# A change to a kernel

A Trainium2 kernel in raw Bass. Each change is traced through the code before it is run; then its result is given, and at the end why.

## The inputs

From the reference program:

~~~python
kernel_name = 'mk_hybrid_d2_jaxref_r8_2f08df'
~~~

The reference program's inputs, by name, type and shape:

~~~text
L0_attn_a_hidden_states: float32 [1, 1024, 256]
L0_attn_a_Wq: float32 [256, 256]
L0_attn_a_bq: float32 [256]
L0_attn_a_Wk: float32 [256, 256]
L0_attn_a_bk: float32 [256]
L0_attn_a_Wv: float32 [256, 256]
L0_attn_a_bv: float32 [256]
L0_attn_a_Wo: float32 [256, 256]
L0_attn_a_bo: float32 [256]
L0_attn_a_truth_gate: float32 [1]
L0_attn_a_balance_gate: float32 [1]
L0_attn_a_order_gate: float32 [1]
L0_attn_a_justice_gate: float32 [1]
L0_attn_a_harmony_gate: float32 [1]
L0_attn_b_Wq: float32 [256, 192]
L0_attn_b_Wk: float32 [256, 192]
L0_attn_b_Wv: float32 [256, 384]
L0_attn_b_Wa: float32 [256, 6]
L0_attn_b_Wb: float32 [256, 6]
L0_attn_b_Wg: float32 [256, 384]
L0_attn_b_Wo: float32 [384, 256]
L0_attn_b_conv_wq: float32 [192, 4]
L0_attn_b_conv_wk: float32 [192, 4]
L0_attn_b_conv_wv: float32 [384, 4]
L0_attn_b_A_log: float32 [6]
L0_attn_b_dt_bias: float32 [6]
L0_attn_b_norm_weight: float32 [64]
L0_ffn_W_up: float32 [1024, 256]
L0_ffn_W_gate: float32 [1024, 256]
L0_ffn_W_down: float32 [256, 1024]
L1_attn_a_key: float32 [2, 256, 256]
L1_attn_a_value: float32 [2, 256, 256]
L1_attn_a_Wqkv: float32 [768, 256]
L1_attn_a_Wproj: float32 [256, 256]
L1_attn_a_bproj: float32 [256]
L1_attn_b_Wqd: float32 [256, 64]
L1_attn_b_Wqu: float32 [64, 256]
L1_attn_b_Wqr: float32 [64, 1024]
L1_attn_b_Wkvd: float32 [256, 64]
L1_attn_b_Wku: float32 [64, 256]
L1_attn_b_Wvu: float32 [64, 256]
L1_attn_b_Wkr: float32 [256, 64]
L1_attn_b_Wo: float32 [256, 256]
L1_ffn_gate_w: float32 [8, 256]
L1_ffn_w_up: float32 [704, 256]
L1_ffn_w_gate: float32 [704, 256]
L1_ffn_w_down: float32 [256, 704]
L1_ffn_up_A: float32 [8, 16, 256]
L1_ffn_up_B: float32 [8, 704, 16]
L1_ffn_gate_A: float32 [8, 16, 256]
L1_ffn_gate_B: float32 [8, 704, 16]
L1_ffn_down_A: float32 [8, 16, 704]
L1_ffn_down_B: float32 [8, 256, 16]
~~~

## The kernel

This version passes the check below. Parts that the changes do not touch are left out, as marked.

~~~python
from contextlib import ExitStack
import numpy as np
import concourse.bass as bass
from concourse import mybir
F32 = mybir.dt.float32
BF16 = mybir.dt.bfloat16
U32 = mybir.dt.uint32
ALU = mybir.AluOpType
ACT = mybir.ActivationFunctionType
AX = mybir.AxisListType
P = 128
S = 1024
D = 256
NT = S // P
KT = D // P
HALF = 512
NH2 = S // HALF
HEADS = 16
# ... lines 19 to 21 left out
class Core:
    def __init__(self, nc, ctx):
        self.nc, self.ctx, self.n, self.sems = nc, ctx, 0, []
        self.X = self.sb("x_tokens", [P, NT, D], F32)
        self.XNT = self.sb("xn_features", [P, KT, S], F32)
        self.ident = self.sb("identity", [P, P], F32)
        self.ones = self.sb("ones_row", [1, P], F32)
        self.ones_sq = self.sb("ones_square", [P, P], F32)
        self.stats = self.sb("bn_stats", [P, NT, 6], F32)
        self.mv = self.sb("mean_var", [P, NT, 2], F32)
        self.std, self.rstd = self.sb("std", [P, NT], F32), self.sb("rstd", [P, NT], F32)
        self.shift = self.sb("minus_mean_rstd", [P, NT], F32)
        self.eps = self.sb("norm_eps", [P, 1], F32)
        self.arena = self.sb("arena", [P, ARENA], F32)
        self.next_sems, self.retired = [], []
        self.stored = nc.alloc_semaphore("stored")
        self.psum = self.ps("psum", [P, 8, HALF], F32)
# ... lines 39 to 41 left out
    def ps(self, name, shape, dt):
        return self.ctx.enter_context(self.nc.psum_tensor(name, shape, dt))
    def sem(self, name):
        self.n += 1
        self.sems.append(self.nc.alloc_semaphore(f"{name}_{self.n}"))
        return self.sems[-1]
# ... lines 48 to 52 left out
        self.retired += self.sems
        self.sems, self.next_sems = self.next_sems, []
    def clear_retired(self):
        self.nc.clear_and_free_semaphores(self.retired)
# ... lines 57 to 69 stand in the diff
        dve.wait_ge(self.summed, 2 * p + 2)
        for i in (2 * p, 2 * p + 1):
            dve.bn_aggr(self.core.mv[:, i, :], self.core.stats[:, i, :]).then_inc(self.mv_done, 1)
    def inverse(self, dve, p):
        core, two, t = self.core, slice(2 * p, 2 * p + 2), 2 * p + 1
# ... lines 75 to 79 left out
        dve.tensor_scalar(self.xn[:, t, :], core.X[:, t, :], core.mv[:, t, 0:1], core.rstd[:, t:t + 1],
                          ALU.subtract, ALU.mult).then_inc(self.xn_odd, 1)
    def dve(self, dve, t):
        self.stats(dve, t)
        if t % 2:
            self.moments(dve, t // 2)
        elif t:
# ... lines 87 to 92 stand in the diff
        if t:
            dve.wait_ge(added, t)
            self.stats(dve, t - 1)
        if t >= 4 and t % 2 == 0:
            self.inverse(dve, t // 2 - 2)
# ... lines 98 to 116 stand in the diff
            if p:
                take(p - 1)
        take(self.PAIRS - 1)
# ... lines 120 to 133 stand in the diff
                      start=True, stop=True)
    def pe_behind(self, pe, t):
        behind = t - self.behind - 1
        if behind >= 0 and behind % 2 == 0:
# ... lines 138 to 155 stand in the diff
            def _(sp):
                for p in range(Norm.PAIRS):
                    sp.dma_start(X[:, 2 * p:2 * p + 2, :], x_dram[2 * p * P:(2 * p + 2) * P, :].rearrange(
                        "(t p) d -> p t d", p=P)).then_inc(x_loaded[p], 16)
                gates.load_rows(sp)
# ... lines 161 to 177 left out
            def _(pe):
# ... lines 179 to 181 left out
                for p in range(Norm.PAIRS):
                    norm.pe(pe, p)
                    if p == 2:
                        pe.wait_ge(norm.taken, 2)
# ... lines 186 to 189 left out
            def _(pool):
                pool.memset(core.eps[:], LN_EPS).then_inc(made, 1)
                pool.memset(ident[:], 0.0).then_inc(zeroed, 1)
# ... lines 193 to 201 left out
class Ternary:
    HEADS_EACH, FROM = HEADS // 3, 1
    def __init__(self, core, sources, scope):
        self.core, self.sources = core, sources
        self.scale = core.sb("ternary_scales", [P, 3], F32, scope)
        self.ups = core.sb("w_up_signs", [P, KT, DE], BF16, scope)
        self.gates = core.sb("w_gate_signs", [P, KT, DE], BF16, scope)
        self.downs = core.sb("w_down_signs", [P, NE, D], BF16, scope)
    def begin(self, scope):
        core, n = self.core, KT * DE // SLICES
# ... lines 212 to 216 left out
        self.half = core.sb("half_scales", [P, 2], F32, scope)
# ... lines 218 to 228 left out
    def act(self, act, n):
        h, c = n // NT, n % NT
        i, j = h // self.HEADS_EACH, 2 * (h % self.HEADS_EACH - self.FROM) + c // 4
        if i < 3 and c % 4 == 1 and 0 <= j < SLICES:
            if j == 0:
                act.wait_ge(self.loaded[i], 16)
            if i + j:
                act.wait_ge(self.summed, SLICES * i + j)
            act.activation(self.magnitudes[:], self.raw[:, j, :], ACT.Abs,
                           accum_out=self.sums[:, j:j + 1]).then_inc(self.summed, 1)
# ... lines 239 to 265 left out
def ternary_ffn(nc, core, tag, weights, loads, early=None):
    scale, ups, gates, downs = weights.scale, weights.ups, weights.gates, weights.downs
    X, XNT, psum = core.X, core.XNT, core.psum
    sem = lambda n: core.sem(tag + n)
    x_high, x_rest, x_mid, x_low = (sem("_x_" + n) for n in ("high", "rest", "middle", "low"))
    h_high, h_rest, h_mid, h_low = (sem("_h_" + n) for n in ("high", "rest", "middle", "low"))
    proj, act_done, hid, down, added = (sem(n) for n in ("_projected", "_silu", "_hidden", "_down", "_added"))
    x_high_last = sem("_x_high_of_last_features")
    with ExitStack() as tmp:
# ... lines 275 to 280 left out
        norm = Norm(core, tag, tmp, early=early)
        cols = lambda half: slice(half * HALF, (half + 1) * HALF)
        units = [(e, half) for half in range(NH2) for e in range(NE)]
        with nc.Block() as block:
# ... lines 285 to 291 left out
            def _(pe):
                for _ in range(2):
                    pe.matmul(psum[:, 7, :], core.ident[:], XNT[:, 0, 0:HALF], start=True, stop=True)
                for u, (e, half) in enumerate(units):
# ... lines 296 to 298 left out
                    def product(j, part):
                        w = (ups, gates)[j]
                        for k in range(KT):
                            last = pe.matmul(psum[:, 2 * b + j, :], w[:, k, e * P:(e + 1) * P],
                                             XP[:, part, k, cols(half)],
                                             start=(part == 0 and k == 0), stop=(part == 2 and k == KT - 1))
                        if part == 2:
                            last.then_inc(proj, 1)
# ... lines 307 to 332 left out
            def _(act):
# ... lines 334 to 338 left out
                for u in range(len(units) + 2):
# ... lines 340 to 349 left out
                    if u >= 2:
                        e, half = units[u - 2]
                        act.wait_ge(h_rest, u - 1)
                        act.activation(HP[:, 1, e, cols(half)], hr[:, u % 2, :], ACT.Copy).then_inc(h_mid, 1)
                norm.act(act)
            @block.vector
            def _(dve):
                for half in range(NH2):
                    dve.tensor_copy(XP[:, 0, 1, cols(half)], XNT[:, 1, cols(half)]).then_inc(x_high_last, 1)
# ... lines 359 to 366 left out
                for u in range(len(units) + 2):
                    if u < len(units):
                        dve.wait_ge(proj, 2 * u + 2)
# ... lines 370 to 387 left out
                for t in range(NT):
                    dve.wait_ge(down, t + 1)
                    dve.scalar_tensor_tensor(X[:, t, :], psum[:, 4 + t % 4, 0:D], scale[:, 2:3], X[:, t, :],
                                             ALU.mult, ALU.add).then_inc(added, 1)
                    dve.wait_ge(added, t + 1)
                    norm.dve(dve, t)
VW = 32
LEAD = 14
# ... lines 396 to 402 stand in the diff
    CHUNKS = HEADS * NT
    RING, RB, PVB = 3, 4, 7
    end = lambda qt: (qt + 1) * P if causal else S
    pieces = lambda qt: [(a, min(a + HALF, end(qt))) for a in range(0, end(qt), HALF)]
    count = [len(pieces(qt)) for qt in range(NT)]
    TURN_AT = LEAD - 5
    ring = [("rope", h, half) for h in (rope.FIRST if rope else ()) for half in range(NH2)]
    for m in range(LEAD - NT * HEADS, LEAD + NT * HEADS):
# ... lines 411 to 413 left out
        if rope and m in rope.BETWEEN:
            ring += [("rope", rope.BETWEEN[m], half) for half in range(NH2)]
        if m == TURN_AT:
            ring.append(("turn", 0))
        if n >= 0 and n % NT == 3:
            ring.append(("turn", n // NT + 1))
        if rope and n >= 0 and n % NT == rope.AT and n // NT + rope.AHEAD < HEADS:
            ring += [("rope", n // NT + rope.AHEAD, half) for half in range(NH2)]
    ring.append(("turn", HEADS + 1))
    in_ring = {item: i for i, item in enumerate(ring)}
# ... lines 424 to 429 stand in the diff
    by_group = lambda a: a.rearrange(f"p ({tile_of[1:-1]} n) -> p g b n", b=2, n=P)
    def values_of(c, g):
        return (sum(4 * b + g < c for b in range(2)), 2) if causal else (0, 2)
    with ExitStack() as tmp:
        sb = lambda n, shape, dt=F32: core.sb(n, shape, dt, tmp)
# ... lines 435 to 445 left out
        ring_in, ring_out = sem("ring_filled"), sem("ring_taken")
# ... lines 447 to 449 left out
        with nc.Block() as block:
            if prep:
                @block.gpsimd
                def _(pool):
# ... lines 454 to 459 stand in the diff
                            pool.wait_ge(e_done, n + 1)
                            own = pr[:, n % PB, c * P:(c + 1) * P]
                            pool.affine_select(out=own, in_=own, compare_op=ALU.is_ge, fill=0.0, base=0,
                                               pattern=[[1, P]], channel_multiplier=-1).then_inc(masked, 1)
                            h, half = n // NT + rope.AHEAD, c - rope.AT
                            if h < HEADS and 0 <= half < NH2:
                                pool.wait_ge(ring_out, rope_place(h, half) + 1)
                                rope.pool(pool, h, half, s_ready)
            @block.tensor
            def _(pe):
# ... lines 470 to 473 left out
                def max_scores(m):
                    h, qt = m // NT, m % NT
                    if qt == 0 and head_loads:
                        head_loads.wait_max(pe, h)
                    for i, (a, b) in enumerate(pieces(qt)):
                        n = place(m, i)
                        if n >= RING:
                            pe.wait_ge(ring_out, n - RING + 1)
# ... lines 482 to 489 left out
                def turn(h):
                    n = turn_place(h)
                    o = psum[:, RB + n % RING, :]
                    pe.wait_ge(ring_out, n - RING + 1)
                    if h < HEADS:
                        pe.wait_ge(m_done, h + 1)
                        last = pe.transpose(o[0:NT, 2 * P:3 * P], nm[:, h % 2, :], ident[:])
                    if h >= 2:
                        pe.wait_ge(o_kept, h - 1)
                        for b in range(2):
                            last = pe.transpose(o[:, b * P:(b + 1) * P], oT[:, h % 2, b * P:(b + 1) * P], ident[:])
                    last.then_inc(ring_in, 1)
# ... lines 502 to 530 left out
                def rope_in(h):
                    n = rope_place(h, NH2 - 1)
                    if n >= RING:
                        pe.wait_ge(ring_out, n - RING + 1)
# ... lines 535 to 551 left out
                for n in range(CHUNKS):
# ... lines 553 to 555 left out
                    if n % NT == 3:
                        turn(n // NT + 1)
                    if rope and n % NT == rope.AT and n // NT + rope.AHEAD < HEADS:
                        rope_in(n // NT + rope.AHEAD)
                    if n >= LAG:
# ... lines 561 to 567 stand in the diff
                    h, qt = m // NT, m % NT
                    for i, (a, b) in enumerate(pieces(qt)):
                        n = place(m, i)
                        o = psum[:, RB + n % RING, :]
# ... lines 572 to 579 left out
                        last.then_inc(ring_out, 1)
                    if qt == NT - 1:
                        dve.wait_ge(ring_out, n + 1)
                        if h >= 2:
                            dve.wait_ge(ring_in, turn_place(h - 2) + 1)
                        dve.tensor_reduce(nm[:, h % 2, :], mx[:, h % 2, :, :], AX.X, ALU.max, negate=True
                                          ).then_inc(m_done, 1)
                def turned(h):
# ... lines 588 to 602 left out
                    last.then_inc(ring_out, 1)
# ... lines 604 to 607 left out
                def roped(h):
                    for half in range(NH2):
                        dve.wait_ge(ring_in, rope_place(h, half) + 1)
                        rope.dve(dve, h, half, rope_bank(h, half)).then_inc(ring_out, 1)
# ... lines 612 to 617 left out
                for m in range(LEAD):
# ... lines 619 to 621 left out
                    if m == TURN_AT:
                        turned(0)
                for n in range(CHUNKS):
                    if n + LEAD < CHUNKS:
                        row_max(n + LEAD)
                    if n % NT == 3:
                        turned(n // NT + 1)
# ... lines 629 to 634 stand in the diff
                    head_loads.first(sp)
                for h in range(HEADS):
                    if aside:
                        aside.load(sp, h)
                    sp.wait_ge(ring_out, turn_place(h) + 1)
# ... lines 640 to 645 stand in the diff
                    act.wait_ge(pv_ready, (h + 1) * NT)
                    if h >= 2:
                        act.wait_ge(ring_in, turn_place(h) + 1)
                    act.activation(oT[:, h % 2, :], psum[:, PVB, 0:D], ACT.Copy).then_inc(o_kept, 1)
                def move_rope(h):
                    for half in range(NH2):
                        act.wait_ge(ring_out, rope_place(h, half) + 1)
# ... lines 653 to 660 left out
                for n in range(CHUNKS):
# ... lines 662 to 664 left out
                    if rope and n >= NT and c == 0 and n // NT - 1 + rope.AHEAD < HEADS:
                        move_rope(n // NT - 1 + rope.AHEAD)
# ... lines 667 to 669 left out
                    act.activation(pr[:, n % PB, q_from(c):],
                                   psum[:, 2 * (n % 2):2 * (n % 2) + 2, :].rearrange("p a n -> p (a n)")[:, q_from(c):],
                                   ACT.Exp, **exp_kw).then_inc(e_done, 1)
# ... lines 673 to 678 stand in the diff
KROWS = SHIFT_ROW + 1
STACK_SEMS = 4
QK_ORDER = (2, 0, 3, 1)
PARTS_ARENA = 4 * 3 * S // 2
class Gates:
    def __init__(self, core, d):
        self.core, self.d = core, d
        self.rows = core.sb("positions_and_biases", [P, NT + 3 * KT], F32)
        self.pos, self.bqk = self.rows[:, 0:NT], self.rows[:, NT:NT + 2 * KT].rearrange("p (w k) -> p w k", w=2)
        self.bv = self.rows[:, NT + 2 * KT:]
        self.two = core.sb("sigmoids", [1, 2], F32)
        self.g, self.factor = core.sb("gates", [P, 2], F32), core.sb("key_factor", [P, NT], F32)
        self.score_scale = core.sb("score_scale", [P, 1], F32)
        self.loaded, self.rows_in, self.squashed, self.steps, self.all_rows, self.scaled, self.exp_done = (
            core.sem("gates_" + n) for n in ("loaded", "rows_loaded", "exp", "sigmoid", "on_all_rows", "scales", "factor"))
    def load(self, eng):
        eng.dma_start(self.two[:], self.d["gates"].rearrange("(a n) -> a n", a=1)).then_inc(self.loaded, 16)
# ... lines 696 to 700 left out
    def sigmoid(self, dve):
        dve.wait_ge(self.squashed, 1)
        dve.tensor_scalar(self.two[:], self.two[:], 1.0, None, ALU.add).then_inc(self.steps, 1)
# ... lines 704 to 708 left out
    def scales(self, dve):
# ... lines 710 to 713 left out
        dve.tensor_scalar(esc[:], g[:, 0:1], -0.1 / HD ** 0.5, 1.0 / HD ** 0.5, ALU.mult, ALU.add).then_inc(self.scaled, 1)
# ... lines 715 to 723 left out
def attention16_early(sem, core, tag, wq_d, wk_d):
    wq, wk = (core.arena[:, a:a + KT * D].rearrange("p (k n) -> p k n", k=KT)
              for a in (PARTS_ARENA, PARTS_ARENA + KT * D))
    loaded, ready = sem(f"{tag}_wq_wk_loaded"), sem(f"{tag}_qk_projected")
# ... lines 728 to 736 left out
    def early(pe, half):
# ... lines 738 to 740 left out
def attention16(nc, core, tag, early, wv_d, wo_d, bo_d, gates, next_loads, aside=None, next_early=None):
    X, XNT, psum, ident = core.X, core.XNT, core.psum, core.ident
    sem = lambda n: core.sem(f"{tag}_{n}")
    wq, wk, first_loaded, _, _, project, qk_ready = early
    with ExitStack() as tmp:
        sb = lambda n, shape, dt=F32: core.sb(n, shape, dt, tmp)
        O = sb("attended", [P, NT, D])
        wo = sb("wo", [P, KT, D])
        with ExitStack() as tmp2:
# ... lines 750 to 755 left out
            full = sb2("qk_full", [P, 2, S])
            parts = core.arena[:, 0:PARTS_ARENA].bitcast(BF16).rearrange("p (u a n) -> p u a n", u=4, a=3)
            rest = sb2("qk_rest", [P, 2, S])
# ... lines 759 to 761 left out
            stacked = [sem(f"stacked_{i}") for i in range(STACK_SEMS)]
            v_ready, v_done, bias_in = sem("v_projected"), sem("v_kept"), sem("bias_added")
# ... lines 764 to 775 left out
            class Prep:
                @staticmethod
                def bank(n, half):
                    return psum[:, 2 * n + half, :]
                @staticmethod
                def pe(pe):
                    pe.wait_ge(first_loaded, 32)
                    project(pe, 1, 0)
                    for n in range(2):
                        project(pe, n, 1)
                    for half in range(NH2):
                        project(pe, 2, half)
                    project(pe, 3, 0)
                    pe.wait_ge(loaded, 48)
# ... lines 790 to 860 left out
                def dve(dve):
                    for half in range(NH2):
                        for n in range(2):
                            j = NH2 * half + n
                            dve.wait_ge(hi, j + 1)
                            if gates is None:
                                by, op = scale_of(n), ALU.mult
                            else:
                                by, op = bias_of(n), ALU.add
                            dve.scalar_tensor_tensor(rest[:, n, cols(half)], Prep.bank(n, half), by,
                                                     parts[:, ORDER[n], 0, cols(half)], op, ALU.subtract).then_inc(r1, 1)
                            dve.wait_ge(mid, j + 1)
                            dve.tensor_tensor(parts[:, ORDER[n], 2, cols(half)], rest[:, n, cols(half)],
                                              parts[:, ORDER[n], 1, cols(half)], ALU.subtract).then_inc(lo, 1)
                @staticmethod
                def pool(pool):
# ... lines 877 to 895 left out
                    for t in range(NT):
                        pool.tensor_tensor(X[:, t, :], X[:, t, :], bo[:], ALU.add).then_inc(bias_in, 1)
            class Stacks:
                @staticmethod
                def stack(sp, h):
                    f, rows = h // 8, slice((h % 8) * HD, (h % 8 + 1) * HD)
                    n = 2 * f
                    if h >= STACK_SEMS:
                        sp.wait_ge(stacked[h % STACK_SEMS], 96 * (h // STACK_SEMS))
                    copies = lambda o, u, part, r, k: sp.dma_start(
                        o[r, h, :], parts[rows, u, part:part + 1, :].broadcast_to([HD, k, S])
                        ).then_inc(stacked[h % STACK_SEMS], 16)
                    first_of = lambda o, u, r, k: sp.dma_start(
                        o[r, h, :], parts[rows, u, 0:k, :]).then_inc(stacked[h % STACK_SEMS], 16)
# ... lines 910 to 927 left out
                def load(sp, h, ring_in, maxima_of_head, s_ready):
                    if h + STACK_SEMS < HEADS:
                        Stacks.stack(sp, h + STACK_SEMS)
                @staticmethod
                def wait_max(pe, h):
                    pe.wait_ge(stacked[h % STACK_SEMS], 96 * (h // STACK_SEMS + 1))
                @staticmethod
# ... lines 935 to 952 stand in the diff
                def _(sp):
                    next_loads(sp)
            @block.gpsimd
            def _(pool):
                core.clear_retired()
            @block.tensor
            def _(pe):
                for n in range(NH2 * tiles):
# ... lines 961 to 966 left out
                    last.then_inc(turned, 1)
                for t in range(NT):
                    pe.wait_ge(kept, tiles * (t // 4 + 1))
                    if t >= 4:
                        pe.wait_ge(added, t - 3)
# ... lines 972 to 974 left out
                    last.then_inc(ready, 1)
                    norm.pe_behind(pe, t)
            @block.scalar
            def _(act):
                for n in range(NH2 * tiles):
                    half, f = n // tiles, n % tiles
                    act.wait_ge(turned, n + 1)
                    act.activation(OT[:, f, half * HALF:(half + 1) * HALF], psum[:, n % 4, :], ACT.Identity,
                                   bias=0.0 if bias is None else bias[:, f:f + 1]).then_inc(kept, 1)
                norm.act(act)
            @block.vector
            def _(dve):
                for t in range(NT):
                    dve.wait_ge(ready, t + 1)
                    dve.tensor_tensor(X[:, t, :], psum[:, 4 + t % 4, 0:D], X[:, t, :], ALU.add).then_inc(added, 1)
                    norm.dve_behind(dve, t, added)
GH, GK, GV = 6, 32, 64
QKW, VWD = GH * GK, GH * GV
# ... lines 993 to 1002 left out
CB = GH * (S // P) // NBT
# ... lines 1004 to 1019 left out
def gated_delta(nc, core, tag, d, early):
    def keep_busy(pe, bank_of, n):
        for _ in range(n):
            pe.matmul(psum[:, bank_of, :], ident[:], XNT[:, 0, 0:HALF], start=True, stop=True)
    X, XNT, psum, ident = core.X, core.XNT, core.psum, core.ident
    sem = lambda n: core.sem(f"{tag}_{n}")
    with ExitStack() as tmp:
# ... lines 1027 to 1038 left out
        wload, nw_loaded = sem("wo_loaded"), sem("norm_weight_loaded")
        with ExitStack() as mid_scope:
            sbm = lambda n, shape, dt=F32: core.sb(n, shape, dt, mid_scope)
            PT = sbm("p_by_key", [P, GH * NT, P])
# ... lines 1043 to 1103 left out
            with ExitStack() as tmp2:
# ... lines 1105 to 1107 left out
                head_loads = sem("dt_alog_loaded")
                with ExitStack() as tmp3:
# ... lines 1110 to 1112 left out
                    proj, tapped, conv = sem("proj"), sem("tap"), sem("conv")
                    silu, turned, kept = sem("silu"), sem("turned"), sem("kept")
# ... lines 1115 to 1125 left out
                    with nc.Block() as block:
# ... lines 1127 to 1141 left out
                        def _(pe):
# ... lines 1143 to 1153 left out
                            def turn(f):
                                pe.wait_ge(silu, f + 1)
                                for half in range(NH2):
                                    n = 2 * f + half
                                    if n >= 2:
                                        pe.wait_ge(kept, n - 1)
                                    for i in range(4):
                                        t = 4 * half + i
                                        last = pe.transpose(psum[:, 4 + n % 2, i * P:(i + 1) * P],
                                                            Y[:, f, t * P:(t + 1) * P], ident[:])
                                    last.then_inc(turned, 1)
                            def gates(t):
# ... lines 1166 to 1332 left out
            with ExitStack() as tmp2:
# ... lines 1334 to 1336 left out
                turned, kept = sem("qk_turned"), [sem("qk_kept_even"), sem("qk_kept_odd")]
# ... lines 1338 to 1348 left out
                with nc.Block() as block:
# ... lines 1350 to 1364 left out
                    def _(pe):
                        def turn(n):
                            o, i, f, half = turns[n]
                            w = P if f == 0 else QKW - P
                            if n >= 2:
                                pe.wait_ge(kept[n % 2], n // 2)
                            for j in range(4):
                                t = 4 * half + j
                                last = pe.transpose(psum[0:w, n % 2, j * P:(j + 1) * P],
                                                    i[:, t].rearrange("p h c -> p (h c)")[:, f * P:f * P + w], ident[:])
                            last.then_inc(turned, 1)
# ... lines 1376 to 1449 left out
            TT = core.sb("t_inverse_transposed", [P, GH * NT, P], F32, mid_scope)
            nWT = core.sb("minus_w_features", [P, 2, S], F32, mid_scope)
            with ExitStack() as tmp2:
# ... lines 1453 to 1467 left out
                bank = lambda b, i: psum[:, 2 * (b % BANKS) + i, 0:CB * T32].rearrange("p (c n) -> p c n", n=T32)
# ... lines 1469 to 1472 left out
                BANKS = 3
# ... lines 1474 to 1845 left out
NFT = len(FT)
# ... lines 1847 to 1858 left out
    full = (NFT - 1) * P
# ... lines 1860 to 1875 left out
        last = pe.matmul(core.psum[:, LOGITS_BANK, t * NX:(t + 1) * NX], core.XNT[:, k, t * P:(t + 1) * P],
                         w["gate"][:, k, :], start=(k == 0), stop=(k == KT - 1))
# ... lines 1878 to 1885 left out
def routed_ffn(nc, core, tag, w, router_loaded, loaded, all_loaded, next_loads, out_dram=None):
    X, XNT, psum, ident = core.X, core.XNT, core.psum, core.ident
    sem = lambda n: core.sem(f"{tag}_{n}")
    with ExitStack() as tmp:
        sb = lambda n, shape, dt=F32: core.sb(n, shape, dt, tmp)
        MASK = sb("expert_mask", [P, TOPK, S])
        CB = sb("weight_rows", [P, TOPK, S])
# ... lines 1893 to 1895 left out
        with ExitStack() as tmp2:
# ... lines 1897 to 1910 left out
            d_in, d_part, d_done, out_in, added = sem("d_in"), sem("d_part"), sem("d_done"), sem("out_in"), sem("added")
            norm = Norm(core, tag, tmp2) if out_dram is None else None
            D_BANK, OUT_BANK = ((6, 7), (4, 5)), (6, 7, 4, 5)
# ... lines 1914 to 1919 left out
            def tiles(p):
# ... lines 1921 to 1926 left out
            with nc.Block() as block:
# ... lines 1928 to 1938 left out
                def _(pe):
# ... lines 1940 to 2030 left out
                    for t in range(NT):
                        bank = OUT_BANK[t % 4]
# ... lines 2033 to 2173 left out
def latent_attention(nc, core, tag, d, early, next_loads, next_early):
    X, XNT, psum, ident = core.X, core.XNT, core.psum, core.ident
    sem = lambda n: core.sem(f"{tag}_{n}")
    SC = float(1.0 / np.sqrt(np.float32(HD + RD)))
    w1, wplain, first_loaded, _ = early
    with ExitStack() as tmp:
        sb = lambda n, shape, dt=F32: core.sb(n, shape, dt, tmp)
        O = sb("attended", [P, NT, D])
        wo = sb("wo", [P, KT, D])
        with ExitStack() as tmpA:
# ... lines 2184 to 2189 left out
            kT, kTb = sba("k_features", [P, KT, S]), sba("k_features_bf16", [P, KT, S], BF16)
            qT, qTb = sba("q_features", [P, KT, S]), sba("q_features_bf16", [P, KT, S], BF16)
            mQ = sba("mask_by_query", [P, P])
# ... lines 2193 to 2202 left out
            shifted, added, cast, q_zeroed = sem("by_sin_moved"), sem("rotary"), sem("rotary_cast"), sem("q_zero_rows")
# ... lines 2204 to 2206 left out
            wq_loaded, cs_loaded, wo_loaded = sem("wq_loaded"), sem("cos_sin_loaded"), sem("wo_loaded")
# ... lines 2208 to 2224 left out
                def pe(pe):
                    pe.wait_ge(first_loaded, 48)
                    for half in range(NH2):
                        for k in range(KT):
                            last = pe.matmul(psum[:, half, :], w1[:, k, 0:2 * LAT], XNT[:, k, cols(half)],
                                             start=(k == 0), stop=(k == KT - 1))
                        last.then_inc(l_in, 1)
                    pe.wait_ge(rot, 2)
                    for half in range(NH2):
                        for k in range(KT):
                            last = pe.matmul(psum[:, 2 + half, :], w1[:, k, 2 * LAT:], XNT[:, k, cols(half)],
                                             start=(k == 0), stop=(k == KT - 1))
                        last.then_inc(kr_in, 1)
                    pe.wait_ge(l_out, 2)
                    pe.wait_ge(l2_out, 2)
# ... lines 2240 to 2273 left out
                def act(act):
                    for half in range(NH2):
                        act.wait_ge(l_in, half + 1)
                        act.activation(L[:, cols(half)], psum[:, half, :], ACT.Copy).then_inc(l_out, 1)
                    for half in range(NH2):
                        act.wait_ge(kr_cs, half + 1)
                        act.activation(moved[:, half, :], t[RD:, half, :], ACT.Copy).then_inc(kr_moved, 1)
# ... lines 2281 to 2354 left out
            class Rope:
                FIRST, BETWEEN, AT, AHEAD = (0, 1), {3: 2, 7: 3}, 5, 4
                @staticmethod
                def pe(pe, h, bank, ring_in):
                    if h == 0:
                        pe.wait_ge(rot, 4)
                    for half in range(NH2):
                        rows, source = (slice(0, LAT), L) if half == 0 else (slice(LAT, P), L2)
                        pe.matmul(bank(h, half), wq[rows, h, :], source[rows, cols(half)], start=True, stop=True
                                  ).then_inc(ring_in, 1)
                @staticmethod
                def dve(dve, h, half, o):
                    i = NH2 * h + half
                    if i in (1, 2):
                        dve.wait_ge(kr_added, 2)
                    if i >= 3:
                        dve.wait_ge(added, i - 2)
                    return dve.tensor_tensor(t[:, (i + 2) % 3, :], o, cs[:, cols(half)], ALU.mult)
                @staticmethod
                def act(act, h, half):
                    i = NH2 * h + half
                    if i >= 3:
                        act.wait_ge(added, i - 2)
                    act.activation(moved[:, (i + 2) % 3, :], t[RD:, (i + 2) % 3, :], ACT.Copy).then_inc(shifted, 1)
                @staticmethod
                def add(pool, h, half):
                    i = NH2 * h + half
                    pool.wait_ge(shifted, i + 1)
                    pool.tensor_tensor(Q[0:RD, h % QSLOTS, cols(half)], t[0:RD, (i + 2) % 3, :], moved[:, (i + 2) % 3, :],
                                       ALU.add).then_inc(added, 1)
                    pool.wait_ge(added, i + 1)
                    pool.tensor_copy(Qb[0:RD, h % QSLOTS, cols(half)], Q[0:RD, h % QSLOTS, cols(half)]).then_inc(cast, 1)
                @staticmethod
                def pool(pool, h, half, s_ready):
                    if h in Rope.FIRST or h in Rope.BETWEEN.values():
                        return
                    if h >= QSLOTS:
                        pool.wait_ge(s_ready, NT * (h - QSLOTS + 1))
                    Rope.add(pool, h, half)
            class HeadLoads:
# ... lines 2395 to 2408 left out
                def first(sp):
# ... lines 2410 to 2416 left out
                    for h in range(2):
                        HeadLoads.queries(sp, h)
                    for h in range(2):
                        HeadLoads.keys(sp, h)
                    for h in range(2, 4):
# ... lines 2422 to 2429 stand in the diff
                            sp.wait_ge(s_ready, NT * (h + 4 - QSLOTS + 1))
                        if h + 4 == NT:
                            sp.wait_ge(f_cast, 4)
                        HeadLoads.queries(sp, h + 4)
                    if h + 2 < HEADS:
# ... lines 2435 to 2448 left out
                @staticmethod
                def wait_keys(pe, h):
                    if h == 0:
# ... lines 2452 to 2464 stand in the diff
        of = lambda prefix: {k[2:]: a[k] for k in a if k.startswith(prefix)}
        first = attention16_early(core.sem, core, "aa", a["a_wq"], a["a_wk"])
        gates = Gates(core, {"gates": a["a_gates"], "rows": a["a_rows"]})
        load_inputs(nc, core, a["x"], first[3], gates, first)
# ... lines 2469 to 2477 left out
        early = attention16_early(core.next_sem, core, "ac", a["c_wq"], a["c_wk"])
# ... lines 2479 to 2482 left out
        attention16(nc, core, "ac", early, a["c_wv"], a["c_wo"], a["c_bo"], None, routed_loads,
                    next_early=routed_early(core, routed, routed_sems[0]))
        core.layer_done()
        with ExitStack() as latent_scope:
            early = latent_early(core, "la", of("m_"), latent_scope)
            routed_ffn(nc, core, "r0", routed, *routed_sems, early[-1])
# ... lines 2489 to 2550 left out
~~~

## The check

Each version is built for the chip and then run in the instruction-level simulator with its race detector on. The run must end, and the outputs must be finite and agree with the reference within bounds. A version can fail by a data race, a semaphore race, a deadlock, NaN or inf, wrong values, a read of memory that it has not written, or a refusal by the build. The simulator fills memory that was never written with NaN and refuses most reads of bytes that still belong to an earlier tile. The race detector takes semaphore waits and drains, with what follows from them, as order. Queue order serves between TensorE's matmuls and transposes, except in the row-tile case below; on another engine it does not order a compute instruction's write after an earlier compute instruction's read, whatever the distance. It also counts as data races, when nothing orders them, two engines on one PSUM bank and 32-partition quadrant, reads included; two matmuls from different row tiles of one tiling mode into one bank and quadrant; and two Pool instructions in which different Q7 cores both read or both write the same 16 partitions, the cores being counted from each operand's start partition. A wait on an engine's compute instruction covers its earlier compute instructions. Most reads of SBUF or PSUM bytes last written under another tensor's name are refused, padding included.

## Change 1, to the kernel above

~~~diff
--- before.py
+++ after.py
@@ -57,13 +57,16 @@
         self.retired = []
 class Norm:
     PAIRS = NT // 2
-    def __init__(self, core, tag, scope, room=None, awaited=2, early=None, behind=3):
+    def __init__(self, core, tag, scope, room=None, awaited=2, early=None, behind=3, bank=0,
+                 lagging=False, fill=0, afterwards=None, split=True):
         self.core, sem, self.awaited, self.early, self.behind = core, lambda n: core.sem(f"{tag}_next_{n}"), awaited, early, behind
+        self.bank, self.lagging, self.fill, self.afterwards, self.split = bank, lagging, fill, afterwards, split
         self.xn = core.sb("xn", [P, NT, D], F32, scope) if room is None else room
         self.summed, self.mv_done, self.std_done, self.rstd_done, self.shift_done = (
             sem(n) for n in ("summed", "mean_var", "std", "rstd", "shift"))
         self.xn_even, self.xn_odd, self.turned, self.taken = (
             sem(n) for n in ("xn_even", "xn_odd", "transposed", "taken"))
+        self.taken_last = sem("second_features_of_last_taken") if split else None
     def stats(self, dve, t):
         dve.bn_stats(self.core.stats[:, t, :], self.core.X[:, t, :]).then_inc(self.summed, 1)
     def moments(self, dve, p):
@@ -87,6 +90,7 @@
             self.inverse(dve, t // 2 - 1)
         if t == NT - 1:
             self.inverse(dve, self.PAIRS - 1)
+            self.take_last(dve)
     def dve_behind(self, dve, t, added):
         if t >= 3 and t % 2:
             self.moments(dve, (t - 3) // 2)
@@ -98,19 +102,38 @@
         if t == NT - 1:
             dve.wait_ge(added, NT)
             self.stats(dve, NT - 1)
+            self.moments(dve, self.PAIRS - 1)
             self.inverse(dve, self.PAIRS - 2)
-            self.moments(dve, self.PAIRS - 1)
             self.inverse(dve, self.PAIRS - 1)
+            self.take_last(dve)
+    def half_of_pair(self, p, f):
+        core = self.core
+        return core.XNT[:, f, 2 * p * P:(2 * p + 2) * P], core.psum[:, self.bank + (p, 1)[f], f * D:(f + 1) * D]
+    def take_last(self, dve):
+        if self.split:
+            p = self.PAIRS - 1
+            dve.wait_ge(self.turned, p + 1)
+            out, turned = self.half_of_pair(p, 1)
+            dve.tensor_copy(out, turned).then_inc(self.taken_last, 1)
     def act(self, act):
         core = self.core
         def take(p):
             act.wait_ge(self.turned, p + 1)
+            if self.split and p == self.PAIRS - 1:
+                out, turned = self.half_of_pair(p, 0)
+                act.activation(out, turned, ACT.Copy).then_inc(self.taken, 1)
+                return
             act.activation(core.XNT[:, :, 2 * p * P:(2 * p + 2) * P],
-                           core.psum[:, p, :].rearrange("p (f n) -> p f n", f=KT), ACT.Copy).then_inc(self.taken, 1)
-        for p in range(self.PAIRS):
+                           core.psum[:, self.bank + p, :].rearrange("p (f n) -> p f n", f=KT), ACT.Copy).then_inc(self.taken, 1)
+        def root(p):
             act.wait_ge(self.mv_done, 2 * p + 2)
             act.activation(core.std[:, 2 * p:2 * p + 2], core.mv[:, 2 * p:2 * p + 2, 1], ACT.Sqrt,
                            bias=core.eps[:, 0:1]).then_inc(self.std_done, 1)
+        for p in range(self.PAIRS):
+            if not (self.lagging and p == self.PAIRS - 1):
+                root(p)
+            if self.lagging and p == self.PAIRS - 2:
+                root(p + 1)
             act.wait_ge(self.shift_done, p + 1)
             act.activation(self.xn[:, 2 * p, :], core.X[:, 2 * p, :], ACT.Identity, bias=core.shift[:, 2 * p:2 * p + 1],
                            scale=core.rstd[:, 2 * p:2 * p + 1]).then_inc(self.xn_even, 1)
@@ -120,14 +143,17 @@
     def pe(self, pe, p):
         pe.wait_ge(self.xn_even, p + 1)
         pe.wait_ge(self.xn_odd, p + 1)
+        split = self.split and p == self.PAIRS - 1
+        if split:
+            pe.wait_ge(self.taken, 2)
         for f in range(KT):
             for i in range(2):
-                last = pe.transpose(self.core.psum[:, p, f * D + i * P:f * D + (i + 1) * P],
+                last = pe.transpose(self.core.psum[:, self.bank + (1 if split and f else p), f * D + i * P:f * D + (i + 1) * P],
                                     self.xn[:, 2 * p + i, f * P:(f + 1) * P], self.core.ident[:])
         last.then_inc(self.turned, 1)
-    def warm(self, pe, n):
+    def warm(self, pe, n, bank=7):
         for _ in range(n):
-            pe.matmul(self.core.psum[:, 7, 0:P], self.core.ident[:], self.core.ident[:], start=True, stop=True)
+            pe.matmul(self.core.psum[:, bank, 0:P], self.core.ident[:], self.core.ident[:], start=True, stop=True)
     def keep_busy(self, pe, bank, n):
         for _ in range(n):
             pe.matmul(self.core.psum[:, bank, :], self.core.ident[:], self.xn[:, 0:2, :].rearrange("p t d -> p (t d)"),
@@ -138,18 +164,24 @@
             self.pe(pe, behind // 2)
         if t == NT - 1:
             for p in range(behind // 2 + 1, self.PAIRS):
-                if p == self.PAIRS - 1 and self.early:
+                if self.lagging:
+                    if 0 < p < self.PAIRS - 1:
+                        self.warm(pe, self.fill, self.bank + p)
+                elif p == self.PAIRS - 1 and self.early:
                     pe.wait_ge(self.taken, 2)
                     self.early(pe, 0)
                 elif p == self.PAIRS - 1:
-                    self.keep_busy(pe, p, self.awaited)
+                    self.keep_busy(pe, self.bank + p, self.awaited)
                 self.pe(pe, p)
+            if self.afterwards:
+                pe.wait_ge(self.taken, 2)
+                self.afterwards(pe, 0)
 def load_inputs(nc, core, x_dram, loads, gates, first):
     X, ident = core.X, core.ident
     zeroed, made = core.sem("ident_zeroed"), core.sem("consts_made")
     x_loaded = [core.sem(f"x_loaded_{p}") for p in range(Norm.PAIRS)]
     with ExitStack() as tmp:
-        norm = Norm(core, "in", tmp)
+        norm = Norm(core, "in", tmp, split=False)
         spare = core.sb("spare_root", [P, 1], F32, tmp)
         with nc.Block() as block:
             @block.sync
@@ -396,7 +428,7 @@
 LAG = 2
 LOWEST = -3e38
 def attention_heads(nc, core, tag, causal, V, O, q_max, k_max, keys, queries, shift_row, exp_kw,
-                    shift_dt, mask=None, head_loads=None, prep=None, rope=None, aside=None):
+                    shift_dt, out, mask=None, head_loads=None, prep=None, rope=None, aside=None):
     psum, ident = core.psum, core.ident
     sem = lambda n: core.sem(f"{tag}_{n}")
     PB = 4
@@ -424,6 +456,8 @@
     place = lambda m, i: in_ring["max", m, i]
     turn_place = lambda h: in_ring["turn", h]
     rope_place = lambda h, half: in_ring["rope", h, half]
+    out_bank = lambda half: RB + turn_place(HEADS - 1 + half) % RING
+    assert turn_place(HEADS + 1) == turn_place(HEADS) + 1 == turn_place(HEADS - 1) + 2
     rope_bank = lambda h, half: psum[:, RB + rope_place(h, half) % RING, :]
     q_from = lambda c: c * P if causal else 0
     tile_of = "(b g)" if causal else "(g b)"
@@ -454,6 +488,7 @@
                     prep.pool(pool)
                     if aside:
                         aside.pool(pool)
+                    out.pool(pool)
                     if causal:
                         for n in range(CHUNKS):
                             c = n % NT
@@ -561,7 +596,13 @@
                         values(n - LAG)
                 for v in range(CHUNKS - LAG, CHUNKS):
                     values(v)
+                pe.wait_ge(ring_out, turn_place(HEADS - 1) + 1)
+                out.turn(pe, out_bank(0), 0, 0)
                 turn(HEADS + 1)
+                pe.wait_ge(ring_out, turn_place(HEADS) + 1)
+                out.turn(pe, out_bank(1), 0, 1)
+                pe.wait_ge(ring_out, turn_place(HEADS + 1) + 1)
+                out.pe(pe, out_bank)
             @block.vector
             def _(dve):
                 def row_max(m):
@@ -629,6 +670,7 @@
                     if rope and n % NT == rope.AT and n // NT + rope.AHEAD < HEADS:
                         roped(n // NT + rope.AHEAD)
                 turned(HEADS + 1)
+                out.dve(dve, out_bank)
             @block.sync
             def _(sp):
                 if head_loads:
@@ -640,6 +682,7 @@
                     sp.dma_start(shift_row(h).rearrange("a (t p) -> a t p", t=NT), nmT[:, h % 2, :]).then_inc(shift_in, 16)
                     if head_loads:
                         head_loads.load(sp, h, ring_in, place(NT * h + NT - 1, count[NT - 1] - 1) + 1, s_ready)
+                out.sp(sp)
             @block.scalar
             def _(act):
                 def keep_out(h):
@@ -673,6 +716,72 @@
                     if aside:
                         aside.act(act, n)
                 keep_out(HEADS - 1)
+                out.act(act, out_bank)
+class HeadsOut:
+    def __init__(self, core, tag, O, wo, OT, xn, bias=None, x_ready=None, wo_ready=None, next_loads=None, early=None):
+        self.core, self.O, self.wo, self.OT, self.bias = core, O, wo, OT, bias
+        self.x_ready, self.wo_ready, self.next_loads = x_ready, wo_ready, next_loads
+        self.turned, self.first_kept, self.first_kept_late, self.second_kept, self.ready, self.added = (
+            core.sem(f"{tag}_{n}") for n in ("o_turned", "first_features_kept", "first_features_kept_late",
+                                             "second_features_kept", "proj", "added"))
+        self.norm = Norm(core, tag, None, xn, 1, behind=NT - 1, bank=4, lagging=True, fill=8, afterwards=early)
+    def turn(self, pe, bank, f, half):
+        for i in range(4):
+            last = pe.transpose(self.core.psum[:, bank, i * P:(i + 1) * P],
+                                self.O[:, 4 * half + i, f * P:(f + 1) * P], self.core.ident[:])
+        last.then_inc(self.turned, 1)
+    def product(self, pe, t, k):
+        last = pe.matmul(self.core.psum[:, t % 4, 0:D], self.OT[:, k, t * P:(t + 1) * P], self.wo[:, k, :],
+                         start=(k == 0), stop=(k == KT - 1))
+        if k == KT - 1:
+            last.then_inc(self.ready, 1)
+    def pe(self, pe, bank):
+        if self.wo_ready:
+            pe.wait_ge(self.wo_ready, 16)
+        pe.wait_ge(self.first_kept, 1)
+        self.turn(pe, bank(0), 1, 0)
+        self.product(pe, 0, 0)
+        pe.wait_ge(self.first_kept_late, 1)
+        self.turn(pe, bank(1), 1, 1)
+        pe.wait_ge(self.second_kept, 1)
+        self.product(pe, 0, 1)
+        for t in range(1, NT):
+            if t >= 4:
+                pe.wait_ge(self.second_kept, 2)
+                pe.wait_ge(self.added, t - 3)
+            for k in range(KT):
+                self.product(pe, t, k)
+        self.norm.pe_behind(pe, NT - 1)
+    def features(self, f, half):
+        return self.OT[:, f, half * HALF:(half + 1) * HALF]
+    def act(self, act, bank):
+        bias = lambda f: 0.0 if self.bias is None else self.bias[:, f:f + 1]
+        act.wait_ge(self.turned, 1)
+        act.activation(self.features(0, 0), self.core.psum[:, bank(0), :], ACT.Identity, bias=bias(0)).then_inc(self.first_kept, 1)
+        for half in range(NH2):
+            act.wait_ge(self.turned, NH2 + half + 1)
+            act.activation(self.features(1, half), self.core.psum[:, bank(half), :], ACT.Identity,
+                           bias=bias(1)).then_inc(self.second_kept, 1)
+        self.norm.act(act)
+    def dve(self, dve, bank):
+        X = self.core.X
+        dve.wait_ge(self.turned, 2)
+        if self.bias is None:
+            dve.tensor_copy(self.features(0, 1), self.core.psum[:, bank(1), :]).then_inc(self.first_kept_late, 1)
+        else:
+            dve.tensor_scalar(self.features(0, 1), self.core.psum[:, bank(1), :], self.bias[:, 0:1], None,
+                              ALU.add).then_inc(self.first_kept_late, 1)
+        if self.x_ready:
+            dve.wait_ge(self.x_ready, NT)
+        for t in range(NT):
+            dve.wait_ge(self.ready, t + 1)
+            dve.tensor_tensor(X[:, t, :], self.core.psum[:, t % 4, 0:D], X[:, t, :], ALU.add).then_inc(self.added, 1)
+            self.norm.dve_behind(dve, t, self.added)
+    def sp(self, sp):
+        if self.next_loads:
+            self.next_loads(sp)
+    def pool(self, pool):
+        self.core.clear_retired()
 PARTS = 6
 ROWS_012, ROWS_01, ROWS_0 = slice(0, 3 * HD), slice(3 * HD, 5 * HD), slice(5 * HD, 6 * HD)
 SHIFT_ROW = PARTS * HD
@@ -935,18 +1044,24 @@
                 def wait_keys(pe, h):
                     if h == 0:
                         pe.wait_ge(pads, 3)
+            def loads_after(sp):
+                for i in range(STACK_SEMS):
+                    sp.wait_ge(stacked[i], 96 * (HEADS // STACK_SEMS))
+                next_loads(sp)
+            out = HeadsOut(core, tag, O, wo, full, rest[:].rearrange("p u n -> p (u n)").rearrange("p (t d) -> p t d", d=D),
+                           bias=gates.bv if gates else None, x_ready=bias_in, next_loads=loads_after if next_loads else None,
+                           early=next_early)
             attention_heads(nc, core, tag, False, V, O,
                             q_max=lambda h, a, b: QS[0:SHIFT_ROW, h, a:b], k_max=lambda h, a, b: KS[0:SHIFT_ROW, h, a:b],
                             keys=lambda h, c: KS[0:KROWS, h, c * P:(c + 1) * P],
                             queries=lambda h, a, b: QS[0:KROWS, h, a:b], shift_row=lambda h: QS[SHIFT_ROW:KROWS, h, :],
-                            exp_kw={}, shift_dt=BF16, head_loads=Stacks, prep=Prep, aside=aside)
-        project_out(nc, core, tag, O, wo, next_loads, bias=gates.bv if gates else None, early=next_early)
-def project_out(nc, core, tag, O, wo, next_loads, tiles=KT, OT=None, xn=None, bias=None, early=None):
+                            exp_kw={}, shift_dt=BF16, out=out, head_loads=Stacks, prep=Prep, aside=aside)
+def project_out(nc, core, tag, O, wo, next_loads, tiles=KT, OT=None, xn=None, bias=None):
     X, psum, ident = core.X, core.psum, core.ident
     turned, kept, ready, added = (core.sem(f"{tag}_{n}") for n in ("o_turned", "o_features", "proj", "added"))
     with ExitStack() as tmp:
         OT = core.sb("attended_features", [P, tiles, S], F32, tmp) if OT is None else OT
-        norm = Norm(core, tag, tmp, xn, 1, early=early, behind=4)
+        norm = Norm(core, tag, tmp, xn, 1, behind=4, lagging=True, fill=6)
         with nc.Block() as block:
             if next_loads:
                 @block.sync
@@ -2422,8 +2537,6 @@
                         HeadLoads.queries(sp, h)
                 @staticmethod
                 def load(sp, h, ring_in, maxima_of_head, s_ready):
-                    if h == HEADS - 1:
-                        sp.wait_ge(wo_loaded, 16)
                     if h + 4 < HEADS:
                         sp.wait_ge(q_plain[h % 4], 32 * (h // 4 + 1))
                         if h + 4 >= QSLOTS:
@@ -2452,13 +2565,14 @@
                         pe.wait_ge(pads, 4)
                         pe.wait_ge(kr_copied, 3)
                     pe.wait_ge(k_in[h % 2], 16 * (h // 2 + 1))
+            out = HeadsOut(core, tag, O, wo, qT, kT[:].rearrange("p f n -> p (f n)").rearrange("p (t d) -> p t d", d=D),
+                           wo_ready=wo_loaded, early=next_early)
             attention_heads(nc, core, tag, True, V, O,
                             q_max=lambda h, a, b: Qb[:, h % QSLOTS, a:b], k_max=lambda h, a, b: Kb[:, h % 2, a:b],
                             keys=lambda h, c: K[0:SHIFT + 1, h % 2, c * P:(c + 1) * P],
                             queries=lambda h, a, b: Q[0:SHIFT + 1, h % QSLOTS, a:b],
                             shift_row=lambda h: Q[SHIFT:SHIFT + 1, h % QSLOTS, :], exp_kw={"scale": SC},
-                            shift_dt=F32, mask=mQ[:], head_loads=HeadLoads, prep=Prep, rope=Rope)
-        project_out(nc, core, tag, O, wo, next_loads, early=next_early)
+                            shift_dt=F32, out=out, mask=mQ[:], head_loads=HeadLoads, prep=Prep, rope=Rope)
 def build(nc, a, out):
     with ExitStack() as ctx:
         core = Core(nc, ctx)
~~~

### Trace

1. The diff, in order.
 - `Norm` gains `bank`, `lagging`, `fill`, `afterwards`, `split` and the semaphore `taken_last`.
 - `take_last` gives the last pair's second features to VectorE. `moments(3)` moves ahead of `inverse(2)`. `act` factors out `root`.
 - `pe` sends the last pair's f=1 to bank `bank+1`. `pe_behind` gains `warm` and `afterwards`.
 - `load_inputs` takes `split=False`.
 - `attention_heads` takes `out`, with hooks on all five engines and `out_bank`.
 - New class `HeadsOut` uses product banks 0-3, norm banks 4-7 and six semaphores.
 - `attention16` passes `full` as OT, `rest` as xn and `loads_after`. `project_out` loses `early`.
 - Latent attention drops a `wo_loaded` wait on SP, passes `qT` and `kT`, and drops its `project_out` call.

2. Split norm. Does f=1 of pair 3 hit a bank still being read? With `bank=0` it goes to bank 1, columns 256:512, after `pe.wait_ge(self.taken, 2)`, and `taken` reaches 2 when ACT has copied pairs 0 and 1. The later readers are ACT on bank 3 and DVE on bank 1, both after `turned` 4. The two engines are in different banks, so there is no collision.

3. Could `take_last` block? DVE waits for `turned` 4. PE needs `xn_odd` 4, issued earlier by DVE in `inverse(3)`, `xn_even` 4 from ACT, and `taken` 2. ACT does take(1) inside its p=2 trip. Nothing loops back.

4. Lagging order. ACT trips: p=0 root(0); p=1 root(1); p=2 root(2), then root(3), which needs `mv_done` 8; p=3 no root. DVE at t=7 runs stats(7), moments(3), inverse(2), inverse(3). In ACT's own order root(3) is met before ACT asks for `shift_done` 3. The moved line lets root(3) be met without waiting for inverse(2).

5. `HeadsOut` calls `pe_behind(pe, 7)` with `behind=7`: 7-7-1 = -1, so the first branch is skipped. `-1 // 2 + 1` = 0 gives p = 0..3. Warm goes to bank 5 before pe(1) and to bank 6 before pe(2). In `project_out`, behind 4 gives pe(0) at t=5, pe(1) at t=7, then p = 2, 3, with warm in bank 2. All pairs are covered once.

6. Ring banks. RB=4 and RING=3; the assert makes turns 15, 16 and 17 consecutive, so they hold three different banks of 4, 5, 6. `out.turn(bank(0),0,0)` waits for `ring_out` past turn 15 and reads O columns 0:128, heads 0-7, which earlier turns wrote. Turn 17 goes to the third bank. `out.turn(bank(1),0,1)` waits past turn 16. Before f=1 is turned, `ring_out` has passed turn 17, so heads 14 and 15 are in O.

7. `HeadsOut.pe`. bank(0) is rewritten after `first_kept` 1 and bank(1) after `first_kept_late` 1. Product (0,0) opens bank 0, (0,1) closes it, and only other banks are written between. ACT waits `turned` 3, then 4: increments 1 and 2 are f=0, 3 and 4 are f=1, so the counts agree. For t>=4, `second_kept` 2 and `added` t-3 protect OT and the bank being reused.

8. Are norm banks 4-7 free? 4-6 were read by ACT and DVE, covered by `second_kept` 2, `first_kept_late` and `ring_out`. Bank 7 is `PVB`, last read in `keep_out(15)`; turn(17) waits for `o_kept` 16. In `attention16`, bank 0 was read by exp of chunk 126. The wait inside `values` is not printed, so its exact count cannot be quoted.

9. `afterwards` waits `taken` 2 and runs `early(pe, 0)`. Tokens 0..511 of XNT are then written by take(0) and take(1). The bank used by the routed early is `LOGITS_BANK`, whose value is left out. Were it 6 or 7, ACT could still be reading there; this stays open.

10. Operands. `kT[P,2,1024]` viewed as `[P,8,256]` has 2048 elements on both sides. `rest` is the same. ACT and DVE read fp32 PSUM into SBUF, one PSUM input each, and `X + psum` has a single PSUM input. All of these are legal.

11. Pool: `out.pool` runs `clear_retired()` in the heads block. The retired list belongs to an earlier layer, whose blocks have ended; the new semaphores are allocated before the block is traced. Whether an unwaited DMA semaphore is among the retired ones cannot be seen.

12. SP in `attention16`: `loads_after` waits each `stacked[i]` to 96*4 = 384. Each holds 4 heads of 96, so the counts match and the arena parts have been read before `next_loads` writes. The earlier turn 15 wait also puts the projections behind SP.

13. SP in latent attention. Who issues the next layer's loads? Before, `project_out(nc, core, tag, O, wo, next_loads, early=next_early)` issued any that it was given, through its `if next_loads:` block. That call is removed. The replacement is `HeadsOut(core, tag, O, wo, qT, ..., wo_ready=wo_loaded, early=next_early)`, with no `next_loads` argument, so the default `None` holds. `out.sp(sp)` tests `if self.next_loads:` and issues nothing. `attention16` passes the corresponding argument; this call does not.

14. Could another printed line issue them? `HeadLoads.load` shows only queries and keys. A hidden call is implausible beside the old `project_out` one, since each load would then be issued twice. The actual argument at the `build` call is left out. The signature names it as required, and `next_early` is still passed.

15. Consequence. `afterwards` calls `next_early(pe, 0)`, a product with the next layer's first weights. The "ac" call pairs `routed_loads` with `routed_early(core, routed, routed_sems[0])`, whose semaphore is the load's. If latent attention is called in the same way, PE waits for a DMA semaphore that no engine raises. PE stops there, the block never ends, and even without that wait the next layer's `loaded` would stay at 0.

16. The dropped SP wait on `wo_loaded` is replaced by `pe.wait_ge(self.wo_ready, 16)` before the first product. That removal closes.

17. Weighing. Bank and count checks on the printed lines hold. The open risks are `LOGITS_BANK` and the hidden call site. The strongest finding is the lost `next_loads` in latent attention: on every schedule the weights are never requested while their consumer stays. The forecast is a hang with PE waiting on the load semaphore.

Verdict before the run: it deadlocks (chance of passing: 22 in 100).

### Result

The version passed the check. It also gave the right result on a Trainium2 chip.

## Why change 1 passed

A near version failed with a data race:

~~~text
PsumBankConflict: PSUM bank conflict (core 0): Activation READ(psum) and the earlier DVE READ(psum) both use PSUM bank 7, partitions 0-31, and nothing orders them: the earlier instruction is DVE instruction #417 and engine Activation is only synchronized with DVE instructions through #416.
Prior Instruction I-4455 : DVE TensorCopy wait:S[aa_next_transposed_84]>=4 out=[dt.float32@xn_features_2_set+1792:[[2048, 128], [1, 256]]] in=[dt.float32@psum_set+3840:[[4096, 128], [1, 256]]]  update:S[aa_next_second_features_of_last_taken_86]++1
[cut]
~~~

From that version to this one:

~~~diff
--- before.py
+++ after.py
@@ -109,5 +109,5 @@
     def half_of_pair(self, p, f):
         core = self.core
-        return core.XNT[:, f, 2 * p * P:(2 * p + 2) * P], core.psum[:, self.bank + p, f * D:(f + 1) * D]
+        return core.XNT[:, f, 2 * p * P:(2 * p + 2) * P], core.psum[:, self.bank + (p, 1)[f], f * D:(f + 1) * D]
     def take_last(self, dve):
         if self.split:
@@ -144,7 +144,10 @@
         pe.wait_ge(self.xn_even, p + 1)
         pe.wait_ge(self.xn_odd, p + 1)
+        split = self.split and p == self.PAIRS - 1
+        if split:
+            pe.wait_ge(self.taken, 2)
         for f in range(KT):
             for i in range(2):
-                last = pe.transpose(self.core.psum[:, self.bank + p, f * D + i * P:f * D + (i + 1) * P],
+                last = pe.transpose(self.core.psum[:, self.bank + (1 if split and f else p), f * D + i * P:f * D + (i + 1) * P],
                                     self.xn[:, 2 * p + i, f * P:(f + 1) * P], self.core.ident[:])
         last.then_inc(self.turned, 1)
~~~

The easiest place to break is the split of the last pair, where ACT copies features 0 and VectorE copies features 1, both released by `turned` 4.

In the near version both halves sat in bank `self.bank + p`. For the `aa` norm that is 4 + 3 = 7. The message's DVE TensorCopy reads `psum_set+3840`, which is 7·512 + 256: the f=1 half of bank 7. It writes `xn_features_2_set+1792`, which is feature block 1, token 768. The unordered Activation read is not quoted in full; likely it is `take(3)` on columns 0:256. Different columns do not help. The message and the Trainium skill's PSUM page agree that two engines may not read one bank and quadrant unordered.

Here `(p, 1)[f]` and `1 if split and f else p` put f=1 in bank 5. ACT's remaining copies, pairs 2 and 3, read banks 6 and 7. Bank 5 held pair 1, and `pe.wait_ge(self.taken, 2)` holds the new transposes until ACT has copied it. ACT reaches that copy before it needs `turned` 4, so the wait closes no cycle. `load_inputs` keeps `split=False`, so ACT takes the whole bank there.

For latent attention's loads, the printed guard `if next_loads:` already allowed an absent argument. The run shows that nothing waits for ever and that the values are right; it does not show what the call passes.

The trace in hindsight. Steps 14, 15 and 17 went wrong. Step 13 read correctly that the latent `HeadsOut(...)` gets no `next_loads`. Step 14 then used "The signature names it as required" as evidence that real loads were passed. A required parameter can be None, and the removed `project_out` call tested `if next_loads:`. Step 15 carried the `"ac"` pairing of `routed_loads` with `routed_early` over to a call nobody had printed, and step 17 turned that supposition into "on every schedule the weights are never requested". The printed code establishes neither a lost load nor a wait on one, so certainty was not available.

Step 2 did reach the true risk and its closing lines, but worked it only with `bank=0`. In `HeadsOut`, with `bank=4`, the same lines give banks 5, 6 and 7. The suspected fault, the lost loads, caused no hang in this version.

To carry over. When a transposed PSUM tile is shared out between ScalarE and VectorE under one semaphore, check that their halves lie in different banks and that the reused bank's earlier reader is awaited. When a call loses an argument that was guarded by `if`, treat a lost action as certain only if the printed code shows the argument was not None.
